# A change to a kernel

A Trainium2 kernel in Tile for eight cores. Each change is traced through the code before it is run; then its result is given, and at the end why.

## The inputs

From the reference program:

~~~python
kernel_name = 'mk_seq_preln_d1_jaxref_r4_01d07f'
~~~

The reference program's inputs, by name, type and shape, before any split over the cores:

~~~text
L0_attn_x: bfloat16 [16, 512, 256]
L0_attn_W_in: bfloat16 [768, 256]
L0_attn_W_out: bfloat16 [256, 384]
L0_attn_A_log: bfloat16 [384, 8]
L0_attn_B: bfloat16 [384, 8]
L0_attn_C: bfloat16 [384, 8]
L0_attn_ln_in_g: bfloat16 [256]
L0_attn_ln_in_b: bfloat16 [256]
L0_attn_ln_out_g: bfloat16 [256]
L0_attn_ln_out_b: bfloat16 [256]
L0_ffn_w1: bfloat16 [8, 1024, 256]
L0_ffn_w2: bfloat16 [8, 256, 512]
L0_ffn_router_w: bfloat16 [8, 256]
~~~

## The kernel

This version passes the check below.

~~~python
from concourse import mybir
import concourse.bass as bass
from concourse.dve_ops import TENSOR_MUL_SAT
from concourse.libnrt import PhysicalAddress
from concourse.replica_groups import get_dma_mask_from_physical, logical_to_physical_core_id
F32 = mybir.dt.float32
BF = mybir.dt.bfloat16
FH = mybir.dt.float16
U16 = mybir.dt.uint16
I32 = mybir.dt.int32
OP = mybir.AluOpType
AF = mybir.ActivationFunctionType
AX = mybir.AxisListType
D = 256
DI = 384
NG = 24
YS = 64.0
EPS = 1e-5
LN001 = -4.605170185988091
LN09 = -0.10536051565782628
TANH5 = 0.9999092042625951
def input_shard_spec():
    return {"L0_attn_x": (("core_a", "core_b", "hbm"), None, None)}
def kernel(tc, ins, outs):
    nc = tc.nc
    v, s, g, t = nc.vector, nc.scalar, nc.gpsimd, nc.tensor
    out = outs[0]
    x_d = ins["L0_attn_x"][:, :, :].flatten_outer_dims()
    with (
        tc.sbuf_pool(name="cst", bufs=1) as cp,
        tc.sbuf_pool(name="wrk", bufs=2) as wp,
        tc.psum_pool(name="ps", bufs=1) as pp,
    ):
        fctx = tc.sbuf_pool(name="front", bufs=1)
        fp = fctx.__enter__()
        keep = ("big", "every", "x2", "xb", "z2", "pos", "pw", "cnt0", "cnt1", "cnt2", "cnt3", "ixs0", "ixs1", "ixs2", "ixs3", "idb", "idh", "fin", "woutT", "gof",
                "rwT", "jr", "jm", "neghalf", "tri", "ones", "sel16", "e256", "rmp")
        def ct(shape, dt, name):
            return (cp if name in keep else fp).tile(shape, dt, name=name, tag=name)
        x = ct([128, 8, D], BF, "x")
        xv = x_d.rearrange("(c j) d -> c j d", j=8)
        nc.sync.dma_start(x[:, 0:4, :], xv[:, 0:4, :])
        nc.sync.dma_start(x[:, 4:8, :], xv[:, 4:8, :])
        winT = ct([128, 2, 768], BF, "winT")
        nc.sync.dma_start_transpose(winT[:], ins["L0_attn_W_in"][:, :])
        woutT = ct([128, 3, D], BF, "woutT")
        nc.sync.dma_start_transpose(woutT[:], ins["L0_attn_W_out"][:, :])
        big = ct([128, 5, 8192], FH, "big")
        w1v = [big[:, q, :].bitcast(BF).rearrange("p (e k f) -> p e k f", e=4, k=2) for q in (0, 2)]
        w2T = big[:, 4, :].bitcast(BF).rearrange("p (e m d) -> p e m d", e=8, m=4)
        for e in range(8):
            nc.sync.dma_start_transpose(w1v[e // 4][:, e % 4, :, :], ins["L0_ffn_w1"][e])
            nc.sync.dma_start_transpose(w2T[:, e, :, :], ins["L0_ffn_w2"][e])
        every = ct([128, 4, 8, 512], BF, "every")
        evf = every[:].rearrange("p q r f -> p (q r f)")
        def yv(q, a, n):
            return big[:, q, a : a + n]
        par = ct([16, 3, NG, 8], BF, "par")
        for i, n in enumerate(("L0_attn_A_log", "L0_attn_B", "L0_attn_C")):
            s.dma_start(par[:, i, :, :], ins[n][:, :].rearrange("(g p) d -> p g d", p=16))
        gb = ct([128, 2, 2], BF, "gb")
        for i, n in enumerate(("L0_attn_ln_in_g", "L0_attn_ln_in_b")):
            s.dma_start(gb[:, i, :], ins[n][:].rearrange("(k p) -> p k", p=128))
        rw = ct([8, D], BF, "rw")
        s.dma_start(rw[:], ins["L0_ffn_router_w"][:, :])
        gob = ct([128, 2, D], BF, "gob")
        for i, n in enumerate(("L0_attn_ln_out_g", "L0_attn_ln_out_b")):
            s.dma_start(gob[:, i, :], ins[n][:].unsqueeze(0).to_broadcast([128, D]))
        ramp = ct([128, 128], F32, "ramp")
        g.iota(ramp[:], [[1, 128]], base=0, channel_multiplier=-1, allow_small_or_imprecise_dtypes=True)
        idh = ct([128, 128], FH, "idh")
        v.tensor_scalar(idh[:], ramp[:], 0.0, None, OP.is_equal)
        idb = ct([128, 128], BF, "idb")
        v.tensor_scalar(idb[:], ramp[:], 0.0, None, OP.is_equal)
        neghalf = ct([128, 8], F32, "neghalf")
        v.memset(neghalf[:], -0.5)
        gbf = ct([128, 2, 2], F32, "gbf")
        v.tensor_copy(gbf[:], gb[:])
        st1 = ct([128, 8, 6], F32, "st1")
        mv1 = ct([128, 8, 2], F32, "mv1")
        vv = ct([128, 8], F32, "vv")
        r1 = ct([128, 8], F32, "r1")
        nm1 = ct([128, 8], F32, "nm1")
        for j in range(8):
            v.bn_stats(st1[:, j, :], x[:, j, :])
            v.bn_aggr(mv1[:, j, :], st1[:, j, :])
            if j % 4 == 3:
                hs = slice(j - 3, j + 1)
                v.tensor_scalar(vv[:, hs], mv1[:, hs, 1], 1.0 + EPS, EPS * EPS, OP.mult, OP.add)
                g.tensor_tensor(r1[:, hs], vv[:, hs], neghalf[:, hs], OP.pow)
                v.scalar_tensor_tensor(nm1[:, hs], mv1[:, hs, 0], -1.0, r1[:, hs], OP.mult, OP.mult)
        xh = yv(3, 6144, 2048).rearrange("p (j d) -> p j d", j=8)
        for j in range(8):
            if j % 2:
                s.activation(xh[:, j, :], x[:, j, :], AF.Identity, scale=r1[:, j : j + 1], bias=nm1[:, j : j + 1])
            else:
                v.tensor_scalar(xh[:, j, :], x[:, j, :], r1[:, j : j + 1], nm1[:, j : j + 1], OP.mult, OP.add)
        xnT = yv(1, 6144, 2048).rearrange("p (k j c) -> p k j c", k=2, j=8)
        for h in range(2):
            for k in range(2):
                pT = pp.tile([128, 4, 128], FH, name="pT", tag="dy"[(h + k) % 2])
                for jj4 in range(4):
                    t.transpose(pT[:, jj4, :], xh[:, 4 * h + jj4, k * 128 : (k + 1) * 128], idh[:])
                o = xnT[:, k, 4 * h : 4 * h + 4, :]
                if h == 0:
                    s.activation(o, pT[:], AF.Identity, scale=gbf[:, 0, k : k + 1], bias=gbf[:, 1, k : k + 1])
                else:
                    v.tensor_scalar(o, pT[:], gbf[:, 0, k : k + 1], gbf[:, 1, k : k + 1], OP.mult, OP.add)
        r3 = ramp[:].rearrange("q (a b) -> q a b", b=16)
        eq = ct([128, 8, 16], F32, "eq")
        v.tensor_scalar(eq[:], r3, 0.0, None, OP.is_equal)
        dlt = ct([128, 16], F32, "dlt")
        v.tensor_reduce(dlt[:], eq[:].rearrange("q a b -> q b a"), AX.X, OP.add)
        jm = ct([128, 8], F32, "jm")
        v.tensor_reduce(jm[:], eq[:], AX.X, OP.add)
        jr = ct([128, 8], F32, "jr")
        g.iota(jr[:], [[1, 8]], base=0, channel_multiplier=0, allow_small_or_imprecise_dtypes=True)
        jj = ct([128, 8], F32, "jj")
        jcol = ct([128, 1], F32, "jcol")
        v.tensor_tensor(jj[:], jm[:], jr[:], OP.mult)
        v.tensor_reduce(jcol[:], jj[:], AX.X, OP.add)
        sg = ct([128, 8], F32, "sg")
        v.memset(sg[:], 1.0)
        v.memset(sg[:, 1::2], -1.0)
        ram2 = ct([128, 15, 16], F32, "ram2")
        g.iota(ram2[:], [[-16, 15], [1, 16]], base=112, channel_multiplier=-1, allow_small_or_imprecise_dtypes=True)
        eqr = ct([128, 15, 16], FH, "eqr")
        v.tensor_scalar(eqr[:], ram2[:], 0.0, None, OP.is_equal)
        sgp = ct([128, 1], F32, "sgp")
        v.tensor_tensor(jj[:], jm[:], sg[:], OP.mult)
        v.tensor_reduce(sgp[:], jj[:], AX.X, OP.add)
        m7 = ct([128, 1], F32, "m7")
        v.tensor_scalar(m7[:], jcol[:], -1.0, 7.0, OP.mult, OP.add)
        jp1 = ct([128, 8], F32, "jp1")
        v.tensor_scalar(jp1[:], jr[:], 1.0, None, OP.add)
        tri = ct([128, 128], BF, "tri")
        v.tensor_scalar(tri[:], ramp[:], 0.0, None, OP.is_gt)
        ones = ct([128, 128], BF, "ones")
        v.memset(ones[:], 1.0)
        sel16 = ct([128, 128], F32, "sel16")
        v.tensor_copy(sel16[:].rearrange("c (a b) -> c a b", b=16), dlt[:].unsqueeze(1).to_broadcast([128, 8, 16]))
        e256 = ct([128, 8], F32, "e256")
        v.tensor_scalar(e256[:], jr[:], 256.0, -1.0, OP.mult, OP.add)
        rmp = ct([128, 256], FH, "rmp")
        g.iota(rmp[:], [[1, 256]], base=0, channel_multiplier=0, allow_small_or_imprecise_dtypes=True)
        sel = ct([16, 128], BF, "sel")
        v.tensor_copy(sel[:].rearrange("p (j q) -> p j q", q=16), idb[0:16, 0:16].unsqueeze(1).to_broadcast([16, 8, 16]))
        pA = pp.tile([128, 512], F32, name="pA", tag="g0")
        pB = pp.tile([128, 512], F32, name="pB", tag="g1")
        pf = par[:].rearrange("p i g d -> p (i g d)")
        t.matmul(pA[:, 0:384], sel[:], pf[:, 0:384], start=True, stop=True)
        t.matmul(pB[:, 0:192], sel[:], pf[:, 384:576], start=True, stop=True)
        lnd = ct([128, NG, 8], F32, "lnd")
        v.tensor_scalar(lnd[:].rearrange("q g d -> q (g d)"), pA[:, 0:192], LN001, 0.0, OP.max, OP.min)
        v.tensor_scalar(lnd[:], lnd[:], LN09, None, OP.add)
        bw = ct([128, NG, 8], F32, "bw")
        wv = ct([128, NG, 8], F32, "wv")
        s.activation(bw[:].rearrange("q g d -> q (g d)"), pA[:, 192:384], AF.Copy, scale=0.1 * YS)
        v.tensor_tensor(wv[:].rearrange("q g d -> q (g d)"), bw[:].rearrange("q g d -> q (g d)"), pB[:, 0:192], OP.mult)
        def dmul(eng, dst, vals, msk):
            return eng.tensor_tensor(
                dst.rearrange("q g (a p) -> q (g a) p", p=16),
                vals[:].rearrange("q g a -> q (g a)").unsqueeze(2).to_broadcast([128, NG * 8, 16]),
                msk[:].unsqueeze(1).to_broadcast([128, NG * 8, 16]),
                OP.mult,
            )
        dltL = ct([128, 16], F32, "dltL")
        v.tensor_scalar(dltL[:], dlt[:], sgp[:], -1.0, OP.mult, OP.mult)
        eL = ct([128, NG, 8], F32, "eL")
        s.activation(eL[:], lnd[:], AF.Exp, scale=m7[:])
        Lm = yv(1, 0, 3072).rearrange("p (g c) -> p g c", g=NG)
        dmul(g, Lm, eL, dltL)
        tmp = ct([128, NG, 8], F32, "tmp")
        lnds = ct([128, NG], F32, "lnds")
        wds = ct([128, NG], F32, "wds")
        jmb = jm[:].unsqueeze(1).to_broadcast([128, NG, 8])
        v.tensor_tensor(tmp[:], lnd[:], jmb, OP.mult)
        v.tensor_reduce(lnds[:], tmp[:], AX.X, OP.add)
        v.tensor_tensor(tmp[:], wv[:], jmb, OP.mult)
        v.tensor_reduce(wds[:], tmp[:], AX.X, OP.add)
        e3 = ct([128, NG, 8], F32, "e3")
        v.tensor_tensor(e3[:], lnds[:].unsqueeze(2).to_broadcast([128, NG, 8]), jp1[:].unsqueeze(1).to_broadcast([128, NG, 8]), OP.mult)
        s.activation(e3[:], e3[:], AF.Exp)
        d8 = ct([128, NG], F32, "d8")
        v.tensor_copy(d8[:], e3[:, :, 7])
        D8 = evf[:, 0:3072].bitcast(FH).rearrange("p (g c) -> p g c", g=NG)
        s.activation(D8, d8[:].unsqueeze(2).to_broadcast([128, NG, 128]), AF.Copy)
        v.memset(D8.rearrange("q g (b c) -> q g b c", b=2)[:, :, :, 0], 0.0)
        v.tensor_tensor(e3[:], e3[:], wds[:].unsqueeze(2).to_broadcast([128, NG, 8]), OP.mult)
        sgn = ct([128, 8], F32, "sgn")
        v.tensor_scalar(sgn[:], sg[:], -1.0, None, OP.mult)
        v.tensor_tensor(e3[:], e3[:], sgn[:].unsqueeze(1).to_broadcast([128, NG, 8]), OP.mult)
        W3 = yv(1, 3072, 3072).rearrange("p (g c) -> p g c", g=NG)
        w3_ins = dmul(g, W3, e3, dlt)
        ek = ct([128, NG, 8], F32, "ek")
        s.activation(ek[:], lnd[:], AF.Exp, scale=jcol[:])
        v.tensor_tensor(ek[:], ek[:], wv[:], OP.mult)
        kv = ct([128, NG], F32, "kv")
        v.tensor_reduce(kv[:], ek[:], AX.X, OP.add)
        kf = ct([128, NG], FH, "kf")
        v.tensor_scalar(kf[:], kv[:], sgp[:], None, OP.mult)
        pk = pp.tile([128, 8, NG], F32, name="pk", tag="u1")
        for a in range(8):
            t.matmul(pk[:, a, :], eqr[:, 7 - a : 15 - a, :].rearrange("q a b -> q (a b)"), kf[:], start=True, stop=True)
        kv2 = ct([128, NG, 8], F32, "kv2")
        v.tensor_copy(kv2[:].rearrange("q g a -> q a g"), pk[:])
        Km = yv(3, 0, 3072).rearrange("p (g c) -> p g c", g=NG)
        dmul(v, Km, kv2, dlt)
        pR = pp.tile([128, 2, 8], BF, name="pR", tag="u0")
        rwT = ct([128, 2, 8], BF, "rwT")
        for k in range(2):
            t.transpose(pR[:, k, :], rw[:, k * 128 : (k + 1) * 128], idb[0:8, 0:8])
        v.tensor_copy(rwT[:], pR[:])
        gof = ct([128, D], F32, "gof")
        v.tensor_copy(gof[:], gob[:, 0, :])
        X = evf[:, 6144:9216].bitcast(FH).rearrange("p (g j c) -> p g j c", g=NG, j=8)
        T = evf[:, 9216:12288].bitcast(FH).rearrange("p (g j c) -> p g j c", g=NG, j=8)
        xT = yv(3, 3072, 3072).rearrange("p (g c) -> p g c", g=NG)
        Z = ct([128, 8, NG, 16], FH, "Z")
        def inproj(blk):
            gs = slice(8 * blk, 8 * blk + 8)
            for off in (0, 384):
                for hj in range(2):
                    ps = pp.tile([128, 4, 128], F32, name="ps", tag="%s%d" % ("gu"[off // 384], hj))
                    for i in range(4):
                        for k in range(2):
                            t.matmul(
                                ps[:, i, :], xnT[:, k, 4 * hj + i, :],
                                winT[:, k, off + 128 * blk : off + 128 * blk + 128], start=(k == 0), stop=(k == 1),
                            )
                    i_ = ps[:].rearrange("c j (g p) -> c g j p", p=16)
                    if off == 0:
                        v.tensor_scalar(X[:, gs, 4 * hj : 4 * hj + 4, :], i_, 5.0, -5.0, OP.min, OP.max)
                    else:
                        s.activation(T[:, gs, 4 * hj : 4 * hj + 4, :], i_, AF.Tanh)
            Tf = T[:, gs].rearrange("c g j p -> c (g j p)")
            v.tensor_scalar(Tf, Tf, TANH5, -TANH5, OP.min, OP.max)
            pT2 = pp.tile([128, 8, 128], FH, name="pT2", tag="d")
            for gg in range(8):
                t.transpose(pT2[:, gg, :], X[:, 8 * blk + gg, :, :].rearrange("c j p -> c (j p)"), idh[:])
            s.activation(xT[:, gs, :], pT2[:], AF.Copy)
        def ssm(q):
            pu = pp.tile([128, 512], F32, name="pu", tag="a%d" % (q % 2))
            for gg in range(4):
                gi = q * 4 + gg
                t.matmul(pu[:, gg * 128 : gg * 128 + 128], Lm[:, gi, :], xT[:, gi, :], start=True, stop=True)
            S = wp.tile([128, 513], FH, name="S", tag="S")
            v.tensor_tensor_scan(
                S[:, 1:513], D8[:, q * 4 : q * 4 + 4, :].rearrange("q g c -> q (g c)"), pu[:], 0.0, OP.mult, OP.add,
            )
            v.memset(S[:, 0:512].rearrange("q (a c) -> q a c", c=64)[:, :, 0], 0.0)
            py = pp.tile([128, 512], F32, name="py", tag=("y", "u1")[q % 2])
            for gg in range(4):
                gi = q * 4 + gg
                t.matmul(py[:, gg * 128 : gg * 128 + 128], xT[:, gi, :], Km[:, gi, :], start=True, stop=False)
                t.matmul(py[:, gg * 128 : gg * 128 + 128], S[:, gg * 128 : gg * 128 + 128], W3[:, gi, :], start=False, stop=True)
            v.tensor_tensor(
                Z[:, :, q * 4 : q * 4 + 4, :].rearrange("c j g p -> c g j p"),
                py[:].rearrange("c (g j p) -> c g j p", g=4, j=8), T[:, q * 4 : q * 4 + 4, :, :], OP.mult,
            )
        for blk in range(3):
            inproj(blk)
            ssm(2 * blk)
            ssm(2 * blk + 1)
        xb = ct([128, 8, D], F32, "xb")
        with tc.issue_after(w3_ins.ins if hasattr(w3_ins, "ins") else w3_ins):
            g.tensor_tensor(xb[:], x[:], gob[:, 1, :].unsqueeze(1).to_broadcast([128, 8, D]), OP.add)
            for a, b in ((12288, 16384), (3072, 6144)):
                g.memset(evf[:, a:b], 0.0)
        x2 = xb
        z2 = ct([128, 8, D], FH, "z2")
        pos = ct([128, 8, 8], F32, "pos")
        pw = ct([128, 8, 2], F32, "pw")
        cnt = [ct([1, 16], I32, "cnt%d" % h) for h in range(2)]
        ixs = [ct([128, 33], U16, "ixs%d" % h) for h in range(4)]
        for h in range(4):
            v.memset(ixs[h][:, 32:33], 0)
        def wt(shape, dt, name):
            return wp.tile(shape, dt, name=name, tag=name)
        def bc(ap, shape):
            return ap.to_broadcast(shape)
        def attn_out(h):
            js = [2 * h, 2 * h + 1]
            oc = wt([128, 2, D], F32, "oc")
            po = pp.tile([128, 2, D], F32, name="po", tag="gu"[h % 2] + "0")
            for i, j in enumerate(js):
                pz = pp.tile([128, 3, 128], FH, name="pz", tag="a%d" % (j % 2))
                for k in range(3):
                    t.transpose(pz[:, k, :], Z[:, j, 8 * k : 8 * k + 8, :].rearrange("c g p -> c (g p)"), idh[:])
                zT = wt([128, 3, 128], FH, "zT")
                s.activation(zT[:], pz[:], AF.Copy)
                for k in range(3):
                    t.matmul(po[:, i, :], zT[:, k, :], woutT[:, k, :], start=(k == 0), stop=(k == 2))
            v.tensor_scalar(oc[:], po[:], 5.0 * YS, -5.0 * YS, OP.min, OP.max)
            st = wt([128, 2, 6], F32, "st")
            mv = wt([128, 2, 2], F32, "mv")
            for i in range(2):
                v.bn_stats(st[:, i, :], oc[:, i, :])
                v.bn_aggr(mv[:, i, :], st[:, i, :])
            va = wt([128, 2], F32, "va")
            v.tensor_scalar(va[:], mv[:, :, 1], EPS * YS * YS, None, OP.add)
            ro = wt([128, 2], F32, "ro")
            g.tensor_tensor(ro[:], va[:], neghalf[:, 0:2], OP.pow)
            st2 = wt([128, 2, 6], F32, "st2")
            mv2 = wt([128, 2, 2], F32, "mv2")
            nm = wt([128, 2], F32, "nm")
            v.scalar_tensor_tensor(nm[:], mv[:, :, 0], -1.0, ro[:], OP.mult, OP.mult)
            for i in range(2):
                s.activation(oc[:, i, :], oc[:, i, :], AF.Identity, scale=ro[:, i : i + 1], bias=nm[:, i : i + 1])
            g.tensor_tensor(oc[:], oc[:], gof[:].unsqueeze(1).to_broadcast([128, 2, D]), OP.mult)
            x2h = x2[:, 2 * h : 2 * h + 2, :]
            v.tensor_tensor(x2h, oc[:], x2h, OP.add)
            for i, j in enumerate(js):
                v.bn_stats(st2[:, i, :], x2[:, j, :])
                v.bn_aggr(mv2[:, i, :], st2[:, i, :])
            va2 = wt([128, 2], F32, "va2")
            v.tensor_scalar(va2[:], mv2[:, :, 1], EPS, None, OP.add)
            r2 = wt([128, 2], F32, "r2")
            g.tensor_tensor(r2[:], va2[:], neghalf[:, 0:2], OP.pow)
            nm2 = wt([128, 2], F32, "nm2")
            v.scalar_tensor_tensor(nm2[:], mv2[:, :, 0], -1.0, r2[:], OP.mult, OP.mult)
            pz2 = pp.tile([128, 2, 2, 128], FH, name="pz2", tag="dy"[h % 2])
            for i, j in enumerate(js):
                s.activation(z2[:, j, :], x2[:, j, :], AF.Identity, scale=r2[:, i : i + 1], bias=nm2[:, i : i + 1])
                for k in range(2):
                    t.transpose(pz2[:, i, k, :], z2[:, j, k * 128 : k * 128 + 128], idh[:])
            z2T = wt([128, 2, 2, 128], FH, "z2T")
            s.activation(z2T[:], pz2[:], AF.Copy)
            if h % 2 == 0:
                pl_[0] = pp.tile([128, 144], F32, name="rt", tag="gu"[(h // 2) % 2] + "1")
                pl_[1] = pl_[0][:, 0:32].rearrange("c (j e) -> c j e", e=8)
            for i in range(2):
                for k in range(2):
                    t.matmul(pl_[1][:, 2 * (h % 2) + i, :], z2T[:, i, k, :], rwT[:, k, :], start=(k == 0), stop=(k == 1))
        pl_ = [None, None]
        def router(q):
            lg = wt([128, 4, 8], F32, "lg")
            v.tensor_copy(lg[:], pl_[1])
            mx = wt([128, 4, 8], F32, "mx")
            mi = wt([128, 4, 8], U16, "mi")
            for i in range(4):
                v.max(mx[:, i, :], lg[:, i, :])
                v.max_index(mi[:, i, :], mx[:, i, :], lg[:, i, :])
            mk = wt([128, 2, 4, 8], F32, "mk")
            mif = wt([128, 2, 4], F32, "mif")
            v.tensor_copy(mif[:], mi[:, :, 0:2].rearrange("c j k -> c k j"))
            v.tensor_tensor(
                mk[:].rearrange("c k j e -> c (k j) e"), jr[:].unsqueeze(1).to_broadcast([128, 8, 8]),
                mif[:].rearrange("c k j -> c (k j)").unsqueeze(2).to_broadcast([128, 8, 8]), OP.is_equal,
            )
            msk = wt([128, 4, 8], BF, "msk")
            v.tensor_tensor(msk[:], mk[:, 0], mk[:, 1], OP.add)
            m4 = msk[:].rearrange("c (h i) e -> c h i e", i=2)
            pp1 = pl_[0][:, 32:80]
            rk = pp1[:, 0:32].rearrange("c (h i e) -> c h i e", h=2, i=2)
            for i in range(2):
                t.matmul(pp1[:, 32:48].rearrange("c (h e) -> c h e", h=2), ones[:], m4[:, :, i, :], start=(i == 0), stop=(i == 1))
            t.matmul(rk[:, :, 0, :], tri[:], m4[:, :, 0, :], start=True, stop=True)
            t.matmul(rk[:, :, 1, :], ones[:], m4[:, :, 0, :], start=True, stop=False)
            t.matmul(rk[:, :, 1, :], tri[:], m4[:, :, 1, :], start=False, stop=True)
            v.tensor_scalar(cnt[q][:], pp1[0:1, 32:48], 1.0, None, OP.max)
            pr = wt([128, 4, 8], F32, "pr")
            p4 = pos[:, 4 * q : 4 * q + 4, :]
            ph = p4.rearrange("c j e -> c (j e)")
            v.scalar_tensor_tensor(pr[:].rearrange("c j e -> c (j e)"), pp1[:, 0:32], 1.0, msk[:].rearrange("c j e -> c (j e)"), OP.add, OP.mult)
            v.tensor_scalar(ph, pr[:].rearrange("c j e -> c (j e)"), -1.0, None, OP.add)
            v.tensor_tensor(pr[:], pr[:], e256[:].unsqueeze(1).to_broadcast([128, 4, 8]), OP.add)
            ix = wt([128, 2, 4], F32, "ix")
            v.tensor_tensor(mk[:], mk[:], pr[:].unsqueeze(1).to_broadcast([128, 2, 4, 8]), OP.mult)
            v.tensor_reduce(ix[:].rearrange("c k j -> c (k j)"), mk[:].rearrange("c k j e -> c (k j) e"), AX.X, OP.add)
            ixm = wt([128, 8, 8], F32, "ixm")
            v.tensor_tensor(
                ixm[:], ix[:].rearrange("c k j -> c (k j)").unsqueeze(2).to_broadcast([128, 8, 8]),
                jm[:].unsqueeze(1).to_broadcast([128, 8, 8]), OP.mult,
            )
            pi = pl_[0][:, 80:144].rearrange("c (k h m) -> c k h m", k=2, h=2)
            t.matmul(pl_[0][:, 80:144], sel16[:], ixm[:].rearrange("c a m -> c (a m)"), start=True, stop=True)
            for hh in range(2):
                v.tensor_copy(ixs[2 * q + hh][:, 0:32].rearrange("c (k m) -> c k m", k=2), pi[:, :, hh, :])
            dl = wt([128, 4, 8], F32, "dl")
            v.tensor_tensor(dl[:], mx[:], bc(mx[:, :, 0:1], [128, 4, 8]), OP.subtract)
            th = wt([128, 4, 8], F32, "th")
            s.activation(th[:], dl[:], AF.Tanh, scale=0.5)
            den = wt([128, 4, 8], F32, "den")
            v.tensor_scalar(den[:], th[:], -1.0, 1.0, OP.mult, OP.add)
            v.reciprocal(den[:], den[:])
            ex = wt([128, 4, 8], F32, "ex")
            v.tensor_scalar(ex[:], th[:], 1.0, None, OP.add)
            v.tensor_tensor(ex[:], ex[:], den[:], OP.mult)
            sm = wt([128, 4], F32, "sm")
            v.tensor_reduce(sm[:], ex[:], AX.X, OP.add)
            v.reciprocal(sm[:], sm[:])
            v.tensor_tensor(pw[:, 4 * q : 4 * q + 4, :], ex[:, :, 0:2], sm[:].unsqueeze(2).to_broadcast([128, 4, 2]), OP.mult)
        fin = cp.tile([128, 8, D], BF, name="fin")
        ET = mybir.EngineType
        why = "counts of 256 tokens, at least 1"
        sh = {}
        engs = ((t, ET.PE), (v, ET.DVE), (s, ET.Activation))
        nv = {}
        def counts(h):
            for eng, et in engs:
                _, nv[et, h] = nc.values_load_multi_w_load_instructions(
                    cnt[h // 2][0:1, 8 * (h % 2) : 8 * (h % 2) + 8], engines=[et], min_val=1, max_val=256,
                    skip_runtime_bounds_check_because=why,
                )
        def shapes(h, e):
            for eng, et in engs:
                one = (1, nv[et, h][e])
                if eng is t:
                    shp = [[one]]
                elif eng is v:
                    shp = [[one], [one, (256, 2)], [one, (264, 2)]]
                else:
                    shp = [[one, (256, 2)], [one, (264, 2)], [(2, nv[et, h][e]), (1, 2)]]
                sh[et, h, e] = [eng.shape_register(3 * e + q) for q in range(len(shp))]
                eng.move_shape(sh[et, h, e], shp)
        def Yq(h):
            return big[:, 1 + 2 * (h % 2), 0:4096]
        ohs, zds, a1s = {}, {}, {}
        def onehot(h, e):
            if e == 0:
                counts(h)
            shapes(h, e)
            oh = wp.tile([128, 2, 256], BF, name="oh", tag="oh%d" % (e % 2))
            r = sh[ET.DVE, h, e][0]
            for i in range(2):
                v.tensor_scalar(
                    oh[:, i, :].shape_from_register(r), rmp[:].shape_from_register(r),
                    pos[:, 2 * h + i, e : e + 1], None, OP.is_equal,
                )
            ohs[h, e] = oh
        def disp(h, e):
            pd = pp.tile([128, 2, 256], F32, name="pd", tag="d")
            r = sh[ET.PE, h, e][0]
            oh = ohs[h, e]
            for k in range(2):
                for i in range(2):
                    t.matmul(
                        pd[:, k, :].shape_from_register(r), z2[:, 2 * h + i, k * 128 : k * 128 + 128],
                        oh[:, i, :].shape_from_register(r), start=(i == 0), stop=(i == 1),
                    )
            zd = wp.tile([128, 2, 256], BF, name="zd", tag="zd")
            r = sh[ET.Activation, h, e][0]
            s.activation(zd[:].shape_from_register(r), pd[:].shape_from_register(r), AF.Copy)
            zds[h, e] = zd
        def w1(h, e):
            zd = zds[h, e]
            r = sh[ET.PE, h, e][0]
            ra = sh[ET.Activation, h, e]
            rd = sh[ET.DVE, h, e]
            for mm in range(2):
                pg = pp.tile([128, 2, 256], F32, name="pg", tag="g%d" % mm)
                pu = pp.tile([128, 2, 256], F32, name="pu", tag="u%d" % mm)
                for p_, off in ((pg, 0), (pu, 512)):
                    for m2 in range(2):
                        o = off + (2 * mm + m2) * 128
                        for k in range(2):
                            t.matmul(
                                p_[:, m2, :].shape_from_register(r), w1v[e // 4][:, e % 4, k, o : o + 128],
                                zd[:, k, :].shape_from_register(r), start=(k == 0), stop=(k == 1),
                            )
                si = wp.tile([128, 2, 264], FH, name="si", tag="si")
                s.activation(si[:, :, 0:256].shape_from_register(ra[1]), pg[:].shape_from_register(ra[0]), AF.Silu)
                a1 = wp.tile([128, 2, 256], BF, name="a1", tag="a1%d" % mm)
                v.custom_op(
                    TENSOR_MUL_SAT, out=a1[:].shape_from_register(rd[1]), in0=pu[:].shape_from_register(rd[1]),
                    in1=si[:, :, 0:256].shape_from_register(rd[2]), s0=3.0e38, s1=-3.0e38,
                )
                a1s[h, e, mm] = a1
        def w2(h, e):
            py = pp.tile([128, 2, 256], F32, name="py", tag="y")
            r = sh[ET.PE, h, e][0]
            for hh in range(2):
                for m in range(4):
                    t.matmul(
                        py[:, hh, :].shape_from_register(r), w2T[:, e, m, hh * 128 : hh * 128 + 128],
                        a1s[h, e, m // 2][:, m % 2, :].shape_from_register(r), start=(m == 0), stop=(m == 3),
                    )
            r = sh[ET.Activation, h, e]
            Y = Yq(h).rearrange("p (e n q) -> p e q n", e=8, q=2)
            s.activation(Y[:, e].shape_from_register(r[2]), py[:].shape_from_register(r[0]), AF.Copy)
        Gs = {}
        def gather(h):
            Gs[h] = wt([128, 516], F32, "G")
            g.indirect_copy(Gs[h][:], Yq(h).bitcast(F32), ixs[h][:], i_know_this_is_slow=True)
        def combine(h):
            Gh = Gs[h][:].bitcast(FH).rearrange("p (n q) -> p n q", q=2)
            for i in range(2):
                j = 2 * h + i
                pc = pp.tile([128, 2, 2, 128], F32, name="pc", tag="a%d" % i)
                for k in range(2):
                    for hh in range(2):
                        o = k * 256 + i * 128
                        t.matmul(pc[:, k, hh, :], Gh[:, o : o + 128, hh], idh[:], start=True, stop=True)
                f1 = wt([128, D], F32, "f1")
                v.scalar_tensor_tensor(f1[:], pc[:, 0].rearrange("c a b -> c (a b)"), pw[:, j, 0:1], x2[:, j, :], OP.mult, OP.add)
                v.scalar_tensor_tensor(fin[:, j, :], pc[:, 1].rearrange("c a b -> c (a b)"), pw[:, j, 1:2], f1[:], OP.mult, OP.add)
        def moe():
            seq = [(h, e) for h in range(4) for e in range(8)]
            onehot(*seq[0])
            disp(*seq[0])
            onehot(*seq[1])
            for i, (h, e) in enumerate(seq):
                if i + 1 < 32:
                    disp(*seq[i + 1])
                if i + 2 < 32:
                    onehot(*seq[i + 2])
                w1(h, e)
                if i:
                    w2(*seq[i - 1])
                if h and e == 0:
                    gather(h - 1)
                if h and e == 5:
                    combine(h - 1)
                    send(h - 1)
            w2(3, 7)
            gather(3)
            combine(3)
            send(3)
        def send(h):
            mine = fin[:, 2 * h : 2 * h + 2, :].rearrange("c j d -> c (j d)")
            if h == 0:
                cc.wait_entry_barrier(synchronizes=[fin[:]])
            for arm in tc.SwitchCoreId([ET.Pool], n=128):
                rank = arm.logical % 8
                root = arm.logical - rank
                me, dst = [logical_to_physical_core_id(q) for q in (arm.logical, root)]
                pa = PhysicalAddress.from_phys(dst)
                if rank:
                    cc.remote_dma(
                        every[:, h, rank, :], mine, remote_sem=cc.sems[h], pid=pa.pnc, routing_id=pa.rid,
                        dma_engine_mask=get_dma_mask_from_physical(me, dst),
                    )
                else:
                    n = sum(get_dma_mask_from_physical(logical_to_physical_core_id(root + q), dst).bit_count() for q in range(1, 8))
                    cc.wait_inc(cc.sems[h], n, acquire=[every[:, h, 1:8, :]])
            ov = out[:, :, :].flatten_outer_dims().rearrange("(r c j) d -> c r j d", r=8, j=8)[:, :, 2 * h : 2 * h + 2, :]
            nc.sync.dma_start(out=ov[:, 0], in_=mine.rearrange("c (j d) -> c j d", j=2))
            nc.sync.dma_start(out=ov[:, 1:8], in_=every[:, h, 1:8, :].rearrange("c r (j d) -> c r j d", j=2))
        with tc.collective(replica_groups=[list(range(8))], shared_outs=[every[:]], sems=4) as cc:
            for q in range(2):
                attn_out(2 * q)
                attn_out(2 * q + 1)
                router(q)
            with tc.manual_schedule(engines={ET.PE, ET.Activation, ET.DVE}):
                moe()
        fctx.__exit__(None, None, None)
~~~

## The check

Each version is built for the chip and then run in the instruction-level simulator with its race detector on. The run must end, and the outputs must be finite and agree with the reference within bounds. A version can fail by a data race, a semaphore race, a deadlock, NaN or inf, wrong values, a read of memory that it has not written, or a refusal by the build. The simulator fills memory that was never written with NaN and refuses most reads of bytes that still belong to an earlier tile. Tile gives a tile its slot at its first write; tiles of one tag take their slots in the order in which the code first writes them, while other ready work may be reordered; a deadlock over slots is found when the kernel is built.

## Change 1, to the kernel above

~~~diff
--- before.py
+++ after.py
@@ -206,6 +206,26 @@
         v.tensor_copy(kv2[:].rearrange("q g a -> q a g"), pk[:])
         Km = yv(3, 0, 3072).rearrange("p (g c) -> p g c", g=NG)
         dmul(v, Km, kv2, dlt)
+        om = ct([128, NG, 8], F32, "om")
+        s.activation(om[:], lnd[:], AF.Exp)
+        ab = ct([128, NG, 8], F32, "ab")
+        sc = ct([128, NG], F32, "sc")
+        fl = ct([128, NG, 9], BF, "fl")
+        bad = ct([1, 1], I32, "bad")
+        def check_clips():
+            g.tensor_scalar(om[:], om[:], -1.0, 1.0, OP.mult, OP.add)
+            g.tensor_scalar(ab[:], bw[:], 0.0, None, OP.abs_max)
+            g.tensor_tensor(ab[:], ab[:], om[:], OP.divide)
+            g.tensor_scalar(fl[:, :, 0:8], ab[:], 10.0 * 0.1 * YS, None, OP.is_gt)
+            g.tensor_scalar(ab[:], wv[:], 0.0, None, OP.abs_max)
+            g.tensor_tensor(ab[:], ab[:], om[:], OP.divide)
+            v.tensor_reduce(sc[:], ab[:], AX.X, OP.add)
+            g.tensor_scalar(fl[:, :, 8], sc[:], YS, None, OP.is_gt)
+            pfl = pp.tile([1, 216], F32, name="pfl", tag="y")
+            t.matmul(pfl[:], ones[:, 0:1], fl[:].rearrange("q g d -> q (g d)"), start=True, stop=True)
+            cntb = ct([1, 1], F32, "cntb")
+            v.tensor_reduce(cntb[:], pfl[:], AX.X, OP.add)
+            v.tensor_scalar(bad[:], cntb[:], 1.0, None, OP.min)
         pR = pp.tile([128, 2, 8], BF, name="pR", tag="u0")
         rwT = ct([128, 2, 8], BF, "rwT")
         for k in range(2):
@@ -258,10 +278,57 @@
                 Z[:, :, q * 4 : q * 4 + 4, :].rearrange("c j g p -> c g j p"),
                 py[:].rearrange("c (g j p) -> c g j p", g=4, j=8), T[:, q * 4 : q * 4 + 4, :, :], OP.mult,
             )
+        def stepwise():
+            xs = yv(1, 0, 6144).rearrange("p (j g b c) -> p j g b c", j=8, g=6, b=2)[0:16]
+            dec = ct([16, NG, 8], F32, "dec")
+            s.activation(dec[:], lnd[0:16], AF.Exp)
+            v.tensor_scalar(dec[:], dec[:], -1.0, None, OP.mult)
+            b01 = ct([16, NG, 8], F32, "b01")
+            v.tensor_scalar(b01[:], par[:, 1], 0.1, None, OP.mult)
+            cf = ct([16, NG, 8], F32, "cf")
+            v.tensor_copy(cf[:], par[:, 2])
+            hst = ct([16, 6, 2, 8], F32, "hst")
+            inc = ct([16, 6, 2, 8], F32, "inc")
+            yst = ct([16, 6, 2], F32, "yst")
+            for gq in range(4):
+                gs = slice(6 * gq, 6 * gq + 6)
+                for j in range(8):
+                    nc.sync.dma_start(out=xs[:, j].rearrange("p g b c -> p g (b c)"), in_=xT[16 * j : 16 * j + 16, gs, :])
+                v.memset(hst[:], 0.0)
+                def over_b(w):
+                    return w[:, gs, :].unsqueeze(2).to_broadcast([16, 6, 2, 8])
+                with tc.For_i(0, 64, 1) as i:
+                    for j in range(8):
+                        xj = xs[:, j, :, :, bass.ds(i, 1)]
+                        v.tensor_tensor(inc[:], xj.to_broadcast([16, 6, 2, 8]), over_b(b01), OP.mult)
+                        v.tensor_tensor(hst[:], hst[:], over_b(dec), OP.mult)
+                        v.tensor_tensor(hst[:], hst[:], inc[:], OP.add)
+                        v.tensor_scalar(hst[:], hst[:], 5.0, -5.0, OP.min, OP.max)
+                        v.tensor_tensor(inc[:], hst[:], over_b(cf), OP.mult)
+                        v.tensor_reduce(yst[:], inc[:], AX.X, OP.add)
+                        v.tensor_scalar(yst[:], yst[:], 5.0, -5.0, OP.min, OP.max)
+                        v.tensor_scalar(xj, yst[:].unsqueeze(3), YS, None, OP.mult)
+                for j in range(8):
+                    nc.sync.dma_start(out=xT[16 * j : 16 * j + 16, gs, :], in_=xs[:, j].rearrange("p g b c -> p g (b c)"))
+            for q in range(6):
+                pyt = pp.tile([128, 4, 128], FH, name="pyt", tag="y")
+                for gg in range(4):
+                    t.transpose(pyt[:, gg, :], xT[:, 4 * q + gg, :], idh[:])
+                v.tensor_tensor(
+                    Z[:, :, q * 4 : q * 4 + 4, :].rearrange("c j g p -> c g j p"),
+                    pyt[:].rearrange("c g (j p) -> c g j p", p=16), T[:, q * 4 : q * 4 + 4, :, :], OP.mult,
+                )
         for blk in range(3):
             inproj(blk)
             ssm(2 * blk)
             ssm(2 * blk + 1)
+        with tc.issue_after(w3_ins.ins if hasattr(w3_ins, "ins") else w3_ins):
+            check_clips()
+        flag = nc.values_load(
+            bad[0:1, 0:1], min_val=0, max_val=1, skip_runtime_bounds_check_because="a count clamped to 1",
+        )
+        with tc.If(flag > 0):
+            stepwise()
         xb = ct([128, 8, D], F32, "xb")
         with tc.issue_after(w3_ins.ins if hasattr(w3_ins, "ins") else w3_ins):
             g.tensor_tensor(xb[:], x[:], gob[:, 1, :].unsqueeze(1).to_broadcast([128, 8, D]), OP.add)
~~~

### Trace

1. The diff, hunk by hunk.
- Hunk 1 adds front-pool tiles `om`, `ab`, `sc`, `fl`, `bad`, an ACT `Exp` into `om`, and `check_clips()` (GpSimd arithmetic, one matmul into `pfl` on PSUM tag `y`, two VectorE reductions, an int32 result).
- Hunk 2a adds `stepwise()`: `xs` over `big[0:16, 1, 0:6144]`, six small tiles, sync DMAs between `xT` and `xs`, four `For_i(0, 64, 1)` loops, and six `pyt` tiles on tag `y` that feed new writes of `Z`.
- Hunk 2b calls `check_clips()` after the three blocks, loads `bad` into registers, and runs `stepwise()` under `tc.If(flag > 0)`.

2. Space. `om`, `ab`, `dec`, `b01` and `cf` take 24*8*4 = 768 bytes each on a partition, so 3840. `fl` takes 24*9*2 = 432, `hst` and `inc` 384 each, and `sc`, `yst`, `bad` and `cntb` under 200 together. The growth is about 5.2 KiB. The constants are near 134 KiB (`big` 80, `every` 32, `xb` 8, the rest small), the front pool near 25 KiB and the doubled work pool near 33 KiB. The sum is below 200 KiB against about 208 usable, so more than 5 KiB remains.

3. PSUM. The tags in use are `d`, `y`, `g0`, `g1`, `u0`, `u1`, `a0`, `a1`: eight banks. `pfl` is 216*4 = 864 bytes and `pyt` is 4*128*2 = 1024 bytes; both fit one bank and neither adds a tag.

4. Could tag `y` deadlock? Its first writes in code order are an early `pT`, `py` for q = 0, 2, 4, then `pfl`, then `pyt` six times, then `pz2` for h = 1. `py` of q = 4 is freed by its product into `Z`. `pfl` needs `fl`, which needs `om`, `bw`, `wv`, the VectorE reduction into `sc` and the GpSimd queue; none waits for a later `y` tile. `pfl` is freed by `v.tensor_reduce(cntb[:], pfl[:], AX.X, OP.add)`. No cycle is found.

5. Are all operands of the matmul written? `fl[:, :, 0:8]` is written by the first `is_gt`, and `fl[:, :, 8]` by the second. Together they fill all nine columns of 24 groups, 216 values. `ones[:, 0:1]` is bf16 like `fl`, so the operands match, and the output is [1, 216] fp32. `start=True` clears the bits, so a stale partial sum is not added.

6. Engine legality in `check_clips`. The GpSimd instructions touch `om`, `ab`, `bw`, `wv`, `sc` and `fl`, all in SBUF. The PSUM read of `pfl` is on VectorE. The Trainium skill's PSUM page bars GpSimd from PSUM, and that rule is kept. `divide` and `abs_max` on GpSimd are new; the Trainium skill does not give a list of ALU operations for that engine, so this remains a risk without a line against it.

7. Can a division give inf? `lnd` is clamped to at most 0 and then lowered by 0.105, so `exp` is at most 0.9 and `om` is at least 0.1. No zero divisor arises.

8. Are the thresholds right? `bw` is 0.1*64*B, and `10.0 * 0.1 * YS` is 64. With |x| at most 5, the state stays within 5 when 0.1|B|/(1-d) is at most 1, which is `ab` at most 64. For the output, the sum of |0.1*64*B*C|/(1-d) must be at most 64, which is `YS`. Both match. `bad` becomes min(count, 1), inside the declared range 0 to 1.

9. `issue_after(w3_ins)` for GpSimd: `w3_ins` is the GpSimd product into `W3`, which comes earlier. The added GpSimd instructions depend on `lnd`, `bw` and `wv`, not on anything behind them. The second `issue_after` block now stands past the `If`; its target is already issued on the same engine. Whether the builder takes an edge across that boundary is not shown by a printed line.

10. Aliasing of `xs`. `big[:, 1, 0:6144]` holds `Lm` (0:3072) and `W3` (3072:6144). Their last readers are the matmuls of `ssm(5)`, before `stepwise`. `xnT` starts at 6144 and is untouched. Expert weights lie in planes 0, 2 and 4. Plane 1 is next written by `Yq` for even h. Tile orders these as accesses to one tile, `big`.

11. Index check of `xs`: 8*6*2*64 = 6144, so c = 64. `xT` is the transpose of `(j p)`, so partition 16*j+p holds position j. For gq = 0, j = 0 the DMA moves [16, 6, 128] from partitions 0:16, groups 0:6. For gq = 1, j = 4 it moves partitions 64:80, groups 6:12. For gq = 3, j = 7 it moves partitions 112:128, groups 18:24. All are inside the tile, and only dim 0 steps partitions.

12. The recurrence. At i = 0, j = 0, `hst` was set to zero; x is multiplied by `b01`, the old state by `dec`, then sum, clip, product with `cf`, reduction over 8 and clip. j runs 0 to 7 inside i, so time is 8*i + j; b separates columns 0:64 and 64:128, matching the scan's reset every 64 columns. The middle i = 32 carries `hst` from i = 31, and i = 63 ends at column 63 of each half. The next gq resets `hst`.

13. Sign and scale. `dec` is negated `exp(lnd)`; the original alternates sign through `sg` and keeps positive decay over eight steps, which agrees. `lnd[0:16]` holds channels 0 to 15 of each group because `sel` repeats them per j. The output is multiplied by `YS` and is at most 320, within fp16. The original products also carry `YS`, through `wv`. `T` is still the gate because the memsets of `evf` cover 12288:16384 and 3072:6144, not 9216:12288.

14. Could VectorE operands in different quadrants hang? Every loop tile and `xs` starts at partition 0, so the two SBUF inputs share a quadrant. Free patterns are [6, 2, 8], three dims, with zero steps for broadcasts. Same-engine read-after-write needs a wait; Tile generates those.

15. Transposes back: `xT[:, 4*q+gg, :]` is fp16, as are `idh` and `pyt`, and each run is 128 even-length elements. `pyt` has one PSUM input to VectorE; `T` is in SBUF. q = 0 covers groups 0:4 and q = 5 covers 20:24, so `Z` is fully rewritten.

16. The untaken branch. `Z` and `xT` were written before it, so nothing after the `If` depends on a tile written only inside it. Tiles `dec` to `yst` and `pyt` have no reader outside. The loops and branch precede `tc.collective`, so none of this core's own sends is in flight. Parameters come from the replicated inputs, and no step lets this branch wait on another core.

17. Weighing. No fault follows from the printed lines. The remaining risk is the builder's treatment of `For_i` inside `If`, the edge across it, and GpSimd `divide`. The riskiest new access is the reuse of `Lm` and `W3` as `xs`, closed by Tile's tracking of `big` and by `ssm(2 * blk + 1)` preceding `stepwise()`. The forecast is a pass.

Verdict before the run: it passes the check (chance of passing: 70 in 100).

### Result

The version was refused by the build.

~~~text
AssertionError: tensor_scalar on nc.gpsimd: op0=abs_max and op1=bypass must each be one of bypass, add, subtract, mult, max, min, is_equal, is_gt, is_ge, is_le, is_lt, the Pool engine's TENSOR_SCALAR op set (neuron-cc: NCC_IXCG966 "Instruction engine check failed (Pool)"; a bit-vector op pair is a Vector-engine-only form there, NCC_IBIR766). not_equal and the bit-vector ops run on nc.vector.tensor_scalar; divide, pow, mod and abs_max on neither engine's tensor_scalar
~~~

## Trying a fix

The message names a `tensor_scalar` on `nc.gpsimd` with op0 `abs_max` and op1 bypass, and adds that `abs_max` is allowed on neither engine's `tensor_scalar`. Two added lines of `check_clips()` have that form: `g.tensor_scalar(ab[:], bw[:], 0.0, None, OP.abs_max)` and the same line over `wv`. The message quotes no line of the kernel; the first is likely the one that stopped the build, and the second would be refused too. Step 6 listed the operation only as a risk. Moving the line to VectorE unchanged would not help. A repair has to form |w| with other operations: max(-w, w) is exactly that. `v.scalar_tensor_tensor` takes -1.0 with `mult`, then `max` against the same tensor, in one instruction per line. The two `divide` lines are `tensor_tensor`, outside this message, and stay.

~~~diff
--- before.py
+++ after.py
@@ -215,8 +215,8 @@
         def check_clips():
             g.tensor_scalar(om[:], om[:], -1.0, 1.0, OP.mult, OP.add)
-            g.tensor_scalar(ab[:], bw[:], 0.0, None, OP.abs_max)
+            v.scalar_tensor_tensor(ab[:], bw[:], -1.0, bw[:], OP.mult, OP.max)
             g.tensor_tensor(ab[:], ab[:], om[:], OP.divide)
             g.tensor_scalar(fl[:, :, 0:8], ab[:], 10.0 * 0.1 * YS, None, OP.is_gt)
-            g.tensor_scalar(ab[:], wv[:], 0.0, None, OP.abs_max)
+            v.scalar_tensor_tensor(ab[:], wv[:], -1.0, wv[:], OP.mult, OP.max)
             g.tensor_tensor(ab[:], ab[:], om[:], OP.divide)
             v.tensor_reduce(sc[:], ab[:], AX.X, OP.add)
~~~

No `abs_max` is left, and both replacements give the same values in `ab`, so the thresholds of 64 keep their meaning. No tile or byte is added. Both inputs start at partition 0, and Tile orders VectorE against GpSimd on `ab`. The first refusal may have hidden others: `divide` in the two GpSimd `tensor_tensor` lines, `For_i` inside `If`, and the second `issue_after` block, whose edge crosses the `If`. These remain untested and weigh heavily. Chance of passing: 54 in 100.

The patched version was refused by the build.

~~~text
AssertionError: tensor_tensor on nc.gpsimd: divide with in0 dt.float32, in1 dt.float32 and out dt.float32 has no Pool-engine datapath: with a floating-point out the Pool engine runs only pow, or add, subtract and mult on floating-point inputs (neuron-cc: NCC_IBIR766 "the Pool engine only supports pow/add/subtract/mult for float TensorTensor", or NCC_IXCG966 / NCC_IXCG083 when in0 is a 32- or 64-bit integer); use nc.vector.tensor_tensor
~~~

### A second try, on top of the first

The first try's cause was right: no `abs_max` is refused any more, and a second fault that it hid now shows. The message names `tensor_tensor` on `nc.gpsimd` with `divide` and float32 for in0, in1 and out. With a floating-point output, the Pool engine runs only pow, or add, subtract and mult on floating-point inputs. `check_clips()` has `g.tensor_tensor(ab[:], ab[:], om[:], OP.divide)` twice, after the |bw| line and after the |wv| line; `ab` and `om` are both F32. Both divide by the same `om`, which is at least 0.1. A repair has to supply that quotient from allowed operations. One `v.reciprocal` of `om`, an instruction `router` already uses, followed by two GpSimd `mult` products does so and keeps the products on GpSimd. No later line reads `om` as a divisor.

~~~diff
--- before.py
+++ after.py
@@ -215,9 +215,10 @@
         def check_clips():
             g.tensor_scalar(om[:], om[:], -1.0, 1.0, OP.mult, OP.add)
+            v.reciprocal(om[:], om[:])
             v.scalar_tensor_tensor(ab[:], bw[:], -1.0, bw[:], OP.mult, OP.max)
-            g.tensor_tensor(ab[:], ab[:], om[:], OP.divide)
+            g.tensor_tensor(ab[:], ab[:], om[:], OP.mult)
             g.tensor_scalar(fl[:, :, 0:8], ab[:], 10.0 * 0.1 * YS, None, OP.is_gt)
             v.scalar_tensor_tensor(ab[:], wv[:], -1.0, wv[:], OP.mult, OP.max)
-            g.tensor_tensor(ab[:], ab[:], om[:], OP.divide)
+            g.tensor_tensor(ab[:], ab[:], om[:], OP.mult)
             v.tensor_reduce(sc[:], ab[:], AX.X, OP.add)
             g.tensor_scalar(fl[:, :, 8], sc[:], YS, None, OP.is_gt)
~~~

The GpSimd instructions left in `check_clips()` use only `mult`, `add` and `is_gt`, all in the sets that the two messages print. The reciprocal is at most 10, so no inf arises, and a quotient moves only by rounding around 64. No space is added. What stays open is what the build has not yet reached: `For_i` inside `If`, the loop's dynamic slice, and the `issue_after` edge across the branch. These keep the odds moderate. Chance of passing: 60 in 100.

The patched version passed the check.

The run confirms that the build accepts both replacements and that the outputs agree; it was not run on a chip. It also clears `For_i` inside `If` and the edge across the branch for the build. It does not show that `flag` was ever 1, so `stepwise()` may not have been exercised. The patch cures both faults. It gives up GpSimd for the two absolute values and adds a VectorE reciprocal; the test itself stays.

## Why change 1 failed

Two rules decide the case, both from the build's messages: a GpSimd `tensor_scalar` takes only the listed operations, and a GpSimd `tensor_tensor` on floats takes only pow, add, subtract and mult. Before the change the kernel had no `g.tensor_scalar`, and each `g.tensor_tensor` used `pow`, `mult` or `add`. Both refusals fall when the instruction is built, so no order of events matters.

On a chip. The build refuses this version, so no program exists and nothing reaches a chip.

The trace in hindsight. Step 6 went wrong. It noticed that "`divide` and `abs_max` on GpSimd are new" and left the point open. Step 17 then carried only `divide` beside the forecast of a pass and dropped `abs_max`, the operation refused first. The runs showed that `divide` was a fault too, so both halves of the open point were real.

Step 17 also named the reuse of `Lm` and `W3` as the riskiest new access, although that lay behind tracked accesses to `big`. Its other worries, the loop inside `If` and the edge across it, did not stop the patched version.

Step 4 listed only one early `pT` on tag `y`; `"dy"[(h + k) % 2]` gives `y` to two of the four. It also left out `pz2` for h = 3 and the `py` tiles of `w2`, which come later. Neither changes its conclusion.

To carry over. When a change adds GpSimd arithmetic, check each operation against the engine's list for that instruction form: `tensor_scalar` refuses `abs_max`, `divide`, `pow` and `mod`, on VectorE as well, while a float `tensor_tensor` on GpSimd takes `pow`, `add`, `subtract` and `mult` but not `divide`.
